# A change to a kernel

A Trainium2 kernel in raw Bass. Each change is traced through the code before it is run; then its result is given, and at the end why.

## The inputs

From the reference program:

~~~python
kernel_name = 'mk_gnn_ffn_d2_gnn_r16_70a71f'
~~~

The reference program's inputs, by name, type and shape:

~~~text
x: float32 [6250, 256]
src: int32 [100000]
dst: int32 [100000]
edge_attr_64: float32 [100000, 64]
L0_gnn_u: float32 [64, 128]
L0_gnn_W1: float32 [448, 512]
L0_gnn_b1: float32 [512]
L0_gnn_W2: float32 [512, 256]
L0_gnn_b2: float32 [256]
L0_ffn_Wr: float32 [256, 8]
L0_ffn_br: float32 [8]
L0_ffn_W1: float32 [8, 256, 512]
L0_ffn_b1: float32 [8, 512]
L0_ffn_W2: float32 [8, 512, 256]
L0_ffn_b2: float32 [8, 256]
L0_ffn_gamma: float32 [256]
L0_ffn_beta: float32 [256]
L1_gnn_W: float32 [256, 256]
L1_ffn_gate_w: float32 [256, 8]
L1_ffn_gate_b: float32 [8]
L1_ffn_w1: float32 [8, 256, 1024]
L1_ffn_b1: float32 [8, 1024]
L1_ffn_w2: float32 [8, 1024, 256]
L1_ffn_b2: float32 [8, 256]
~~~

## The kernel

This version passes the check below. Parts that the changes do not touch are left out, as marked.

~~~python
import concourse.bass as bass
from concourse import mybir
from contextlib import ExitStack
NODES, EDGES, D, DE, DG = 6250, 100000, 256, 64, 128
P = 125
T, ET = NODES // P, EDGES // P
GT = 2
G, N = T // GT, GT * P
EB = 10
B = ET // EB
K = 5
HID0, HID1, HID2 = 512, 512, 1024
E, CAP = 8, 977
# ... lines 14 to 16 left out
CB = (4, 12, 8, 8, 8, 20, 8, 8, 4)
CFIRST = tuple(sum(CB[:c]) for c in range(len(CB)))
CLAST = tuple(CFIRST[c] + CB[c] - 1 for c in range(len(CB)))
GA = 14
BR = 128
TB = -(-NODES // BR)
CG = tuple(-(-((EB * P * n + TB * (BR - 1)) // BR) // GA) for n in CB)
GFIRST = tuple(sum(CG[:c]) for c in range(len(CB)))
NGA = sum(CG)
CW = DE + 1
RW = CW + 2
PB = 7
ND = 5
DB = CFIRST[ND]
CAPS = (2, 3, 2, 2, 2)
RANGES = ((288, (0, 1), 0), (352, (2,), 0), (464, (3,), 0), (304, (4,), 0), (304, (4,), 304))
SPAN = (288, 288, 352, 464, 608)
FIRST_OF = (0, 0, 2, 3, 4)
NK = 48
KD = GA * sum(CG[:ND]) + max(CAPS)
# ... lines 37 to 44 left out
WN = 96
HB0 = 2 * DB
NHB = 2 * B - HB0
NB = NODES + 128
IW = 128 + E
# ... lines 50 to 53 left out
SW = 100
WIDE_AT = NGA - CG[-1]
# ... lines 56 to 61 left out
ROW_PARTS = (slice(0, 120), slice(120, P))
PW = 16 * len(ROW_PARTS)
CT = ET // G
ZSEM = (0, 1, 2, 2, 3, 3, 4, 4, 4)
HW = EB // 2
# ... lines 67 to 74 stand in the diff
    def __init__(self, sem=None):
        self.sem, self.base, self.k = sem, 0, 0
    def up(self):
        self.k += 1
        return 1
    def value(self):
        return self.base + self.k
def in_turns(eng, steps, body, total, head, tail, unit, first=0):
    per = 0
    for g in range(first, first + head):
        had = steps.value()
        body(g)
        per = steps.value() - had
    start = steps.value()
    with eng.Fori((first + head) // unit, (total - tail) // unit) as i:
        for s in range(unit):
            g = i * unit + s
            steps.base, steps.k = start + (g - first - head) * per, 0
            body(g, s)
            assert steps.k == per
    steps.base, steps.k = start + (total - tail - first - head) * per, 0
# ... lines 96 to 105 stand in the diff
    f32, f32r, bf16, i32, u32 = mybir.dt.float32, mybir.dt.float32r, mybir.dt.bfloat16, mybir.dt.int32, mybir.dt.uint32
    ALU, ACT, AX = mybir.AluOpType, mybir.ActivationFunctionType, mybir.AxisListType.X
    ctx = ExitStack()
    with ctx:
# ... lines 110 to 150 left out
        before = sb("before", [P, P])
        ones_all = sb("ones", [128, P])
        ones = ones_all[0:P, :]
        iota_f = sb("lo_iota", [128, 2 * P])
        lo_iota = iota_f[0:P, :]
# ... lines 156 to 161 left out
        windows = sb("windows", [1, 2 * B])
        met = sb("met", [P, 1])
        in_order = sb("in_order", [1, 1], i32)
        away = sb("away", [P, 2, EB])
        iota_i = sb("iota_i", [128, 2 * P], i32)
        neg_half = sb("neg_half", [P, T])
        stat = sb("stat", [P, 2, GT, 6])
# ... lines 169 to 175 left out
        stat5 = sb("stat5", [P, 5, 6])
        mv5 = sb("mv5", [P, 5, 2])
        mv1 = sb("mv1", [P, T, 2])
        rstd1 = sb("rstd1", [P, T])
# ... lines 180 to 182 left out
        dis = sb("dis", [P, T])
# ... lines 184 to 199 left out
        gw = sb("gw", [128, 2, E])
        gb = sb("gb", [P, E])
        b1E = sb("b1E", [128, 2, 8])
        b2E = sb("b2E", [P, 2, D])
        ps = ctx.enter_context(nc.psum_tensor("ps", [128, 8, 512], f32))
# ... lines 205 to 224 left out
        bk_ge, o = cut(ends, TB, o, GA * max(CG))
# ... lines 226 to 293 left out
        accT = big[:, 0:2 * NB].rearrange("p (c n) -> p c n", c=2)
# ... lines 295 to 321 left out
        row3 = xg_area[:, 16 * T:(16 + XW - D) * T].rearrange("p (t c) -> p t c", t=T)
# ... lines 323 to 334 left out
        acc_gate = wk_area[0:P, 0:2 * T * E].rearrange("p (t c e) -> p t c e", t=T, c=2)
        x_gate = yb[:, :, :, :].rearrange("p s t d -> p (s t d)")[:, 0:T * E]
        x_now = xh[:, 0, 0, :]
        xT1 = ends[:, KEPT:KEPT + 2 * P].rearrange("p (c n) -> p c n", c=2)
        id_gw = hT_flat[:, 3608:3608 + 2 * IW].rearrange("p (c n) -> p c n", c=2)
        tile_end, gate_sum = g50[:, 14, 0:E], g50[:, 15, 0:E]
# ... lines 341 to 356 left out
        logit3, sum3, mean3, hot3 = (r.rearrange("p (t e) -> p t e", t=T) for r in (logit, sum_part, mean_part, expert_hot))
# ... lines 358 to 384 left out
        x3_v = x3_rows.rearrange("(t p) d -> p t d", p=P)
        s_dve, s_pool = sem("dve_steps"), sem("pool_steps")
# ... lines 387 to 389 left out
        s_hist, s_histp, s_pos, s_words = sem("bucket_args"), sem("bucket_products"), sem("positions_set"), sem("place_words_set")
# ... lines 391 to 406 left out
        s_router, s_rprod, s_e1, s_e1x = sem("router_mean_ids_rows"), sem("router_products"), sem("router_args"), sem("softmax_exps")
# ... lines 408 to 415 left out
        s_onto, s_offs, s_gk, s_pair, s_acc = sem("window_select_set"), sem("window_offsets_set"), [sem(f"half_block_gathered{i}") for i in range(4)], sem("window_sums_in_psum"), sem("window_sums_added")
        s_idx = sem("step_indices_set")
        s_dvf, s_branch, s_fzd, s_fs = sem("dve_steps_unsorted"), sem("branch_zeros_set"), sem("node_tables_zeroed"), sem("node_tables_summed")
        s_drow = [sem(f"dst_rows_then_tables_in{i}") for i in range(2)]
        s_mt = [sem(f"msg_scattered{k}") for k in range(K)]
        s_v3, s_r3, s_t3, s_t3e, s_l3 = sem("ln3_var"), sem("ln3_rstd"), sem("x_T_in_psum"), sem("x_T_in_sbuf"), sem("gate_parts_set")
        s_gate, s_grk = sem("gate_args_probs_onehot_slots"), sem("gate_ranks_then_tokens_in_psum")
        s_rows, s_prob = [sem(f"x3_rows_written{i}") for i in range(2)], sem("probabilities_written")
# ... lines 424 to 435 left out
        s_accT, ACCT = s_cmm, G
        s_upd, UPD = s_h0, 4 * G
        s_hplo, HPLO = s_h1, 2 * G
        s_endk, ENDK = s_raw, 32
        s_tabs, TABS = s_t1, G
        s_lnb, LNB = s_v0, 1
        s_z, Z1 = s_csel, G
        s_yr, YR = s_hist, 3 * len(CB)
# ... lines 444 to 450 stand in the diff
        QN = E * ST // GT
        QE = ST // GT
        HALF = (2, 3, 6, 7)
        HALF0 = (2, 3, 6, 1)
        def chunk_of(b):
            return max(c for c in range(len(CB)) if CFIRST[c] <= b)
# ... lines 457 to 462 left out
        def _(sp):
# ... lines 464 to 528 left out
            def store_h(g, s=None):
                last = isinstance(g, int) and g == G - 1
# ... lines 531 to 540 left out
                for p in ROW_PARTS:
                    sp.dma_start(h_v[p, bass.ds(g * GT, GT), :], row_[p]).then_inc(s_hlast[0] if last else s_hw[0], 16)
                for p in ROW_PARTS:
                    sp.dma_start(hp_v[p, bass.ds(g * GT, GT), :], part_[p, :, :, :].bitcast(f32).rearrange("p t k d -> p t (k d)")).then_inc(s_hlast[1] if last else s_hw[1], 16)
            in_turns(sp, steps, store_h, G, 2, 3, 2)
            sp.wait_ge(s_hw[1], PW * (G - 1))
            def load_h(r, h, q, i, slot):
# ... lines 548 to 559 stand in the diff
                    turns(sp, r, h_turn)
            def load_dst(b, s=None):
                s = b % 2 if s is None else s
# ... lines 563 to 568 left out
            def load_tables(g, s=None):
                s = g % 2 if s is None else s
                if not (isinstance(g, int) and g < 2):
# ... lines 572 to 586 stand in the diff
                sp.wait_ge(s_upd, UPD + g + 1)
                for p in ROW_PARTS:
                    sp.dma_start(x3_v[p, n, 0:D], x[p, n, :]).then_inc(s_rows[s], 16)
# ... lines 590 to 602 stand in the diff
            sp.wait_ge(s_gate, 3)
            with nc.allow_non_contiguous_dma(reason="three columns of the experts' rows"):
                for p in ROW_PARTS:
                    sp.dma_start(x3_v[p, :, D:XW], row3[p]).then_inc(s_prob, 16)
            for i in range(2):
                sp.wait_ge(s_rows[i], PW * ((G + 1 - i) // 2))
# ... lines 609 to 621 left out
        def _(act):
# ... lines 623 to 778 left out
            def h_copy(g, s):
                last = isinstance(g, int) and g == G - 1
# ... lines 781 to 845 left out
            def select_nodes(hb, slot):
                if not (isinstance(hb, int) and hb < 4):
                    act.wait_ge(s_pair, hb - 3)
                for i in range(HW):
                    i_ = act.activation(onto[:, slot, i, :], lo_iota[:, 0:WN], ACT.Abs, bias=not_dst[:, bass.ds((HB0 + hb) * HW + i, 1)])
# ... lines 851 to 853 left out
            def adjacency_copy(r, q, i):
                w, s = RANGES[r][0], q % 2
                act.wait_ge(s_adj, ADJ + q + 12 * i + 1)
# ... lines 857 to 865 stand in the diff
                i_ = act.activation(xT1, ps[:, 7, 0:2 * P].rearrange("p (c n) -> p c n", c=2), ACT.Copy)
# ... lines 867 to 877 stand in the diff
                            gate_tile(w)
                    elif r == 3 and isinstance(w, int) and w == T:
                        last_gate_tile()
                    hb = r * 16 + i * 4 + m + 2
                    if not (isinstance(hb, int) and hb + 1 >= NHB):
# ... lines 883 to 893 left out
            def msg_copy(b, s=None):
                s = b % 2 if s is None else s
                act.wait_ge(s_mmm, b + 1)
                if not (isinstance(b, int) and b < 2):
# ... lines 898 to 907 stand in the diff
                act.activation(xTg[:, s], ps[:, 2 + s, 0:2 * N].rearrange("p (c n) -> p c n", c=2), ACT.Copy).then_inc(s_t3e, 1)
            act.wait_ge(s_sched, 1)
            act.wait_ge(s_back, SPARE + 64)
# ... lines 911 to 919 stand in the diff
                for k in range(K):
                    for c in range(8):
                        act.dma_start(node_sum[k].rearrange("(p t) d -> p (t d)", p=P)[:, c * 1632:(c + 1) * 1632], z2[:, 0:1632]).then_inc(s_fzd, 16)
                in_turns(act, steps, msg_copy, B, 2, 2, 2)
                act.wait_ge(s_fzd, 16 * 8 * K)
                in_turns(act, Steps(), gate_copy, G, 4, 3, 2)
                act.activation(gate_sum, ps[0:P, 5, 0:E], ACT.Copy).then_inc(s_t3e, 1)
# ... lines 927 to 955 left out
            def expert(e, es=None):
                last = isinstance(e, int) and e == E - 1
# ... lines 958 to 978 left out
        def _(pool):
# ... lines 980 to 1013 left out
            def root(ready, done, n, out_, in_):
                pool.wait_ge(ready, n)
                nc.gpsimd.tensor_tensor(out_, in_, neg_half[:, 0:in_.shape[1]], ALU.pow).then_inc(done, 1)
# ... lines 1017 to 1078 left out
            def messages(b, s=None):
# ... lines 1080 to 1083 left out
                for i in range(EB):
                    k = i % K
                    if not (isinstance(b, int) and b == 0 and i < K):
                        pool.wait_ge(s_mt[k], b * (16 * EB // K) + 16 * (i // K))
# ... lines 1088 to 1124 stand in the diff
                gather(0, 0)
                in_turns(pool, steps, messages, B, 2, 2, 2)
                root(s_v3, s_r3, 1, row3[:, :, 1:2].rearrange("p t a -> p (t a)"), rstd1[:, :])
            for c in range(T // EB):
# ... lines 1129 to 1131 left out
                nc.gpsimd.tensor_tensor(token_parts[:, c % 2, :, 0, :], hi_hot[:, c % 2],
                                        hi_iota[:, c * EB:(c + 1) * EB].unsqueeze(2).to_broadcast([P, EB, E * ST]), ALU.mult).then_inc(s_tp[1], 1)
# ... lines 1134 to 1179 left out
        def _(dve):
            v = nc.vector
            st = Steps(s_dve)
            unsorted = Steps(s_dvf)
            def settle(c=st):
                dve.wait_ge(c.sem, c.value())
# ... lines 1186 to 1291 left out
            def x_stats(b, s=None, c=st):
                tiles = b * 5
# ... lines 1294 to 1315 left out
            for c in range(ND):
                b_ = EB * CFIRST[FIRST_OF[c]]
                v.tensor_scalar(windows[:, 2 * CFIRST[c]:2 * (CLAST[c] + 1)], dst_f[0:1, b_:b_ + 1].to_broadcast([1, 2 * CB[c]]),
                                float(NB - SPAN[c]), None, ALU.min).then_inc(s_dve, st.up())
            v.tensor_copy(windows[:, HB0:2 * B], dst_f[0:1, HB0 * HW:ET].rearrange("a (b k) -> a b k", k=HW)[:, :, 0:1].rearrange("a b k -> a (b k)")).then_inc(s_sch, 1)
            v.tensor_scalar(bk_ge[0:1, 0:ND * TB], btab[0:1, 0:ND * TB], float(min(CAPS)), None, ALU.is_gt).then_inc(s_dve, st.up())
            settle()
# ... lines 1323 to 1328 stand in the diff
            v.tensor_tensor(not_dst.rearrange("p (b k) -> p b k", k=HW), ps[0:P, 3, 0:2 * B].unsqueeze(2).to_broadcast([P, 2 * B, HW]),
                            dst_f.rearrange("p (b k) -> p b k", k=HW), ALU.subtract).then_inc(s_dve, st.up())
            settle()
            v.tensor_scalar(hits[0], not_dst, 0.0, None, ALU.is_le).then_inc(s_dve, st.up())
            settle()
            for first, last, span in [(CFIRST[c], CLAST[c] + 1, SPAN[c]) for c in range(ND)] + [(DB, B, WN)]:
                n = slice(first * EB, last * EB)
                v.scalar_tensor_tensor(hits[1][:, n], not_dst[:, n], -float(span), hits[0][:, n], ALU.is_gt, ALU.mult).then_inc(s_dve, st.up())
            settle()
            v.tensor_reduce(met[:, :], hits[1], AX, ALU.add).then_inc(s_sch, 1)
# ... lines 1339 to 1526 left out
            def ffn0(g, s=None):
                fixed = isinstance(g, int)
                s = g % 2 if s is None else s
                xs = x[:, bass.ds(g * GT, GT), :]
# ... lines 1531 to 1571 left out
            def add_window(hb, s):
                word = dve.value_load(at_words[0:1, bass.ds(hb, 1)], min_val=0, max_val=NODES)
                word = nc.s_assert_within(word, 0, NODES, skip_runtime_bounds_check_because="a window starts at a node")
                rows = accT[:, :, bass.ds(word, WN)]
# ... lines 1576 to 1579 left out
            def add_range(r):
# ... lines 1581 to 1585 left out
                for c in range(2):
                    rows = accT[:, c, bass.ds(word, w)]
# ... lines 1588 to 1590 left out
            def select_edges(r, h, q, i):
                w, n = RANGES[r][0], STEP_TILES[r]
                s = q % 2
                if not (isinstance(i, int) and q + 12 * i < 2):
                    dve.wait_ge(s_adj, ADJ + q + 12 * i - 1)
                v.tensor_tensor(node_sel[:, s, 0:n, :], near[:, 0:BR].unsqueeze(1).to_broadcast([BR, n, BR]),
# ... lines 1597 to 1606 stand in the diff
            sorted_ = Steps(s_tabs)
            sorted_.base = TABS
            def in_order_sums():
                v.tensor_copy(near[:, 0:2 * P], iota_f[:, :]).then_inc(s_tabs, sorted_.up())
                v.tensor_scalar(near[:, 2 * P:4 * P], iota_f[:, :], 2.0 * P, None, ALU.add).then_inc(s_tabs, sorted_.up())
                for c in range(2):
                    v.tensor_copy(id_gw[:, c, 0:128], ident[:, :]).then_inc(s_tabs, sorted_.up())
                    v.tensor_copy(id_gw[:, c, 128:IW], gw[:, c, :]).then_inc(s_tabs, sorted_.up())
                v.tensor_copy(at_words, windows[0:1, HB0:2 * B]).then_inc(s_tabs, sorted_.up())
# ... lines 1616 to 1626 left out
                for k, (r, c) in enumerate(MADD):
                    o_ = sum(CAPS[j] for j in RANGES[r][1] if j < c)
                    n = STEP_TILES[r]
                    v.tensor_tensor(dst_rel[:, REL_AT[r]:REL_AT[r] + TB * n].rearrange("p (h k) -> p h k", h=TB)[:, :, o_:o_ + CAPS[c]],
                                    kept_dst[:, KEPT_AT[r]:KEPT_AT[r] + TB * n].rearrange("p (h k) -> p h k", h=TB)[:, :, o_:o_ + CAPS[c]],
                                    to_rel[k], ALU.add).then_inc(s_tabs, sorted_.up())
                settle(sorted_)
                for r in range(len(RANGES)):
                    select_edges(r, 0, r * TB, 0)
# ... lines 1636 to 1664 stand in the diff
                    xs = x[:, n, :].rearrange("p a d -> p (a d)")
                    i_ = v.scalar_tensor_tensor(xs, acc[:, n, :].rearrange("p a d -> p (a d)"), dis[:, n], xs, ALU.mult, ALU.add)
                i_.then_inc(s_upd, 1)
            def msg_select(b, s, turn):
                c = unsorted
                dve.wait_ge(s_drow[s], turn * 16)
# ... lines 1671 to 1679 left out
            def sum_tables(g, s, turn):
                c = unsorted
                dve.wait_ge(s_drow[s], turn * (16 * K) + 16 * (B // 2))
                for k in range(1, K):
                    o_ = acc[:, bass.ds(g * GT, GT), :] if k == K - 1 else yb[:, s]
# ... lines 1685 to 1688 left out
            def gate_constants(c):
# ... lines 1690 to 1693 left out
                v.tensor_copy(hi_keys, lo_iota[:, 1:1 + E * ST]).then_inc(c.sem, c.up())
                v.tensor_scalar(lo_keys, lo_iota[:, 0:128], -float(P), None, ALU.add).then_inc(c.sem, c.up())
                v.tensor_scalar(left, e_iota[:, :], -1.0, float(E), ALU.mult, ALU.add).then_inc(c.sem, c.up())
                v.tensor_scalar(one_up, n_iota[:, 0:1], 1.0, None, ALU.add).then_inc(c.sem, c.up())
# ... lines 1698 to 1732 stand in the diff
                by_turns(msg_select, (0, B), unsorted)
                by_turns(sum_tables, (0, G - 1), unsorted)
                sum_tables(G - 1, 0, G // 2 + 1)
                dve.wait_ge(s_fs, G)
                in_turns(dve, Steps(), add_rows, G, 2, 1, 2)
                dve.wait_ge(s_upd, UPD + G)
                in_turns(dve, unsorted, x3_stats, T // 5, 2, 0, 2)
                v.memset(acc_gate, 0.0).then_inc(unsorted.sem, unsorted.up())
                dve.wait_ge(s_l3, G)
                v.tensor_copy(x_gate, ps[0:P, 6, 0:T * E]).then_inc(unsorted.sem, unsorted.up())
# ... lines 1743 to 1749 stand in the diff
            def ts(o_, i0, c1, c2, op0, op1=ALU.bypass):
                v.tensor_scalar(o_, i0, c1, c2, op0, op1).then_inc(s_dve, st.up())
                settle()
            def red(o_, i_, op):
                v.tensor_reduce(o_, i_, AX, op).then_inc(s_dve, st.up())
# ... lines 1755 to 1824 left out
            def expert_out(e, es=None):
                fixed = isinstance(e, int)
                es = e % 2 if es is None else es
                for j in range(QE):
# ... lines 1829 to 1831 left out
                    last = fixed and e == E - 1
# ... lines 1833 to 1879 left out
        def _(pe):
# ... lines 1881 to 2050 left out
            def hidden0(g, s):
                pe.wait_ge(s_xlo, g + 1)
                for i in range(4):
                    if not (isinstance(g, int) and g == 0):
                        pe.wait_ge(s_hBe, g * 4 + (i - 3))
                    for m in (2 * i, 2 * i + 1):
                        f = slice(m * 128, (m + 1) * 128)
                        o_ = ps[:, HALF0[i], m % 2 * N:(m % 2 + 1) * N]
# ... lines 2059 to 2063 left out
            def ffn0(g, s=None):
# ... lines 2065 to 2076 left out
                for t in range(GT):
                    rows, o_ = slice(t * P, (t + 1) * P), ps[0:P, 4 + s, t * D:(t + 1) * D]
# ... lines 2079 to 2119 left out
            def gate_tile(w):
                fixed = isinstance(w, int)
                pe.wait_ge(s_t3e, w + 1)
                if not (fixed and w == 0):
                    for c in range(2):
                        i_ = mm(ps[0:P, 7, 2 * P:2 * P + E], xT1[:, c, :], gw[:, c, :], start=(c == 0), stop=(c == 1))
                if not (fixed and w == T):
# ... lines 2127 to 2145 stand in the diff
                    if r:
# ... lines 2147 to 2159 stand in the diff
                    pe.wait_ge(s_gk[2 * s + j], turns * (16 * HW))
                if not first:
                    pe.wait_ge(s_mcp, b)
# ... lines 2163 to 2165 left out
            def T3(g, s):
                pe.wait_ge(s_upd, UPD + g + 1)
# ... lines 2168 to 2173 left out
            def gate_mm(g):
# ... lines 2175 to 2177 left out
                pe.wait_ge(s_t3e, g + 1)
                for t in range(GT):
                    for c in range(2):
                        i_ = mm(ps[0:P, 6, (g * GT + t) * E:(g * GT + t + 1) * E], xTg[:, s, c, t * P:(t + 1) * P], gw[:, c, :], start=(c == 0), stop=(c == 1))
# ... lines 2182 to 2193 stand in the diff
                with pe.Fori(1, B // 2) as i:
# ... lines 2195 to 2201 stand in the diff
            pe.wait_ge(s_gate, 2)
            mm(ps[0:P, 3, 0:T * E], ones_b, expert_hot, start=True, stop=True)
            mm(ps[0:P, 2, 0:T * E], before_b, expert_hot, start=True, stop=True).then_inc(s_grk, 1)
# ... lines 2205 to 2220 left out
            def hidden5(q, s, es):
                pe.wait_ge(s_t5lo, q + 1)
                for i in range(4):
                    if not (isinstance(q, int) and q == 0):
                        pe.wait_ge(s_h5e, q * 4 + (i - 3))
                    for m in (2 * i, 2 * i + 1):
                        f = slice(m * 128, (m + 1) * 128)
                        for c in range(2):
                            o_ = ps[:, HALF[i], m % 2 * N:(m % 2 + 1) * N]
# ... lines 2230 to 2233 left out
            def out5(q, s, es):
# ... lines 2235 to 2238 left out
                for t in range(GT):
                    rows, o_ = slice(t * P, (t + 1) * P), ps[0:P, 4 + s, t * D:(t + 1) * D]
# ... lines 2241 to 2245 left out
            def expert(e, es=None):
                last = isinstance(e, int) and e == E - 1
# ... lines 2248 to 2281 left out
~~~

## The check

Each version is built for the chip and then run in the instruction-level simulator with its race detector on. The run must end, and the outputs must be finite and agree with the reference within bounds. A version can fail by a data race, a semaphore race, a deadlock, NaN or inf, wrong values, a read of memory that it has not written, or a refusal by the build. The simulator fills memory that was never written with NaN and refuses most reads of bytes that still belong to an earlier tile.

## Change 1, to the kernel above

~~~diff
--- before.py
+++ after.py
@@ -67,8 +67,16 @@
 MEAN, RSTD, PROB = range(D, D + 3)
 XW = D + 3
 EPS = 1e-5
-GATE_BATCHES = ((0, 6), (6, 12), (12, 18), (18, 23))
-GATE_LAST = GATE_BATCHES[-1][1] * GT
+MIDDLE = {h: h - 64 if h < 74 else h - 32 for h in range(64, 78)}
+BEHIND = {h: h - 38 for h in range(52, 80)}
+TURN_OF = {}
+for h in range(52, 80):
+    for tile in ([MIDDLE[h]] if h in MIDDLE else []) + [BEHIND[h]]:
+        TURN_OF[tile] = (len(TURN_OF), h // 4)
+EARLY = len(TURN_OF)
+LATE_SUMS = (5, 6, 23, 24)
+EARLY_TILES = (slice(14, 46), slice(0, 10))
+LATE_TILES = (slice(10, 14), slice(46, 50))
 OUT_COPIES = 5
 FMAX = 3.4028234663852886e38
 class Steps:
@@ -96,10 +104,8 @@
     for g in range(total - tail, total):
         body(g)
 def turns(eng, r, turn):
-    turn(r, 0)
-    with eng.Fori(1, 3) as i:
+    for i in range(4):
         turn(r, i)
-    turn(r, 3)
 def uses(g, s, each):
     return g * (each // 2) + (each - s * (each // 2))
 def build(nc, a, out):
@@ -444,7 +450,7 @@
         s_spare, SPARE = s_back, 16
         s_hlast, HLAST = [s_cst, s_wA], [160, 64]
         s_m3, M3 = s_pos, len(CB)
-        s_gl, GL = s_words, len(CB)
+        s_lns, LNS = s_rprod, 2
         s_col64, COL64 = s_deg, 1
         s_wide, WIDE = s_bAset, 1
         s_tp, TP = [s_bA, s_bAset], [1, WIDE + CG[-1]]
@@ -548,12 +554,23 @@
                 if not (isinstance(i, int) and q + 12 * i < 3):
                     sp.wait_ge(s_prod, PROD + q + 12 * i - 2)
                 sp.dma_start(h_in_r[:, slot].bitcast(f32).rearrange("p k d -> p (k d)"), h_parts.rearrange("(b p) d -> b p d", p=BR)[bass.ds(h, 1)].rearrange("a p d -> p (a d)")).then_inc(s_hin[slot], 16)
+            def store_group(g, rows):
+                n = slice(g * GT, (g + 1) * GT)
+                sp.wait_ge(s_upd, UPD + (EARLY + LATE_SUMS.index(g) if g in LATE_SUMS else max(TURN_OF[k][0] for k in range(g * GT, (g + 1) * GT))) + 1)
+                for p in ROW_PARTS:
+                    sp.dma_start(x3_v[p, n, 0:D], x[p, n, :]).then_inc(rows, 16)
+            def store_turn(turn):
+                for g in range(G):
+                    if g not in LATE_SUMS and max(TURN_OF[k][1] for k in range(g * GT, (g + 1) * GT)) == turn:
+                        store_group(g, s_rows[7 <= g < 19])
             def h_turn(r, i):
                 if isinstance(i, int) and (r, i) == (0, 3):
                     sp.wait_ge(s_hlast[1], HLAST[1] + PW)
                 for k in range(12):
                     q = r * TB + k + 1
                     load_h(r, i * 12 + k + 1, q, i, q % 3)
+                    if k == 5:
+                        store_turn(r * 4 + i - 1)
             def load_parts():
                 for r in range(len(RANGES)):
                     load_h(r, 0, r * TB, 0, r * TB % 3)
@@ -572,15 +589,6 @@
                     sp.wait_ge(s_fs, g - 1)
                 for k in range(K):
                     sp.dma_start(tab[:, s, k], ns_v[k][:, bass.ds(g * GT, GT), :]).then_inc(s_drow[s], 16)
-            with sp.If_eq(sp.to_reg(sp.value_load(in_order[0:1, 0:1], min_val=0, max_val=1)), 1):
-                load_parts()
-            with sp.Else():
-                sp.wait_ge(s_hlast[1], HLAST[1] + PW)
-                sp.wait_ge(s_branch, 1)
-                in_turns(sp, steps, load_dst, B, 2, 2, 2)
-                for k in range(K):
-                    sp.wait_ge(s_mt[k], 16 * EB // K * B)
-                in_turns(sp, steps, load_tables, G, 2, 3, 2)
             def store_x3(g, s=None):
                 s = g % 2 if s is None else s
                 n = bass.ds(g * GT, GT)
@@ -590,13 +598,27 @@
             def load_weights(e, s):
                 sp.dma_start(w1E[:, s], a["L1_ffn_w1"][bass.ds(e, 1)].rearrange("a (c p) f -> p (a c) f", p=128)).then_inc(s_wE[s], 16)
                 sp.dma_start(w2E[:, s], a["L1_ffn_w2"][bass.ds(e, 1)].rearrange("a (c p) d -> p (a c) d", p=128)).then_inc(s_wE[s], 16)
+            with sp.If_eq(sp.to_reg(sp.value_load(in_order[0:1, 0:1], min_val=0, max_val=1)), 1):
+                load_parts()
+                store_turn(19)
+                sp.wait_ge(s_upd, UPD + EARLY + 1)
+                load_weights(0, 0)
+                for g in LATE_SUMS:
+                    store_group(g, s_rows[0])
+            with sp.Else():
+                sp.wait_ge(s_hlast[1], HLAST[1] + PW)
+                sp.wait_ge(s_branch, 1)
+                in_turns(sp, steps, load_dst, B, 2, 2, 2)
+                for k in range(K):
+                    sp.wait_ge(s_mt[k], 16 * EB // K * B)
+                in_turns(sp, steps, load_tables, G, 2, 3, 2)
+                sp.wait_ge(s_upd, UPD + 1)
+                load_weights(0, 0)
+                in_turns(sp, steps, store_x3, G, 2, 3, 2)
             def load_biases(e, s):
                 with nc.allow_non_contiguous_dma(reason="a bias as a column"):
                     sp.dma_start(b1E[:, s], a["L1_ffn_b1"][bass.ds(e, 1)].rearrange("a (c p) -> p (a c)", p=128)).then_inc(s_wE[s], 16)
                 sp.dma_start(b2E[:, s], a["L1_ffn_b2"][bass.ds(e, 1)].rearrange("a d -> (a d)").partition_broadcast(P)).then_inc(s_wE[s], 16)
-            sp.wait_ge(s_upd, UPD + 1)
-            load_weights(0, 0)
-            in_turns(sp, steps, store_x3, G, 2, 3, 2)
             load_weights(1, 1)
             for e in range(2):
                 load_biases(e, e)
@@ -857,9 +879,18 @@
                 if not (isinstance(i, int) and q + 12 * i < 2):
                     act.wait_ge(s_prod, PROD + q + 12 * i - 1)
                 act.activation(adj[:, s, 0:w], ps[:, 2 + s, 0:w], ACT.Copy).then_inc(s_adje, 1)
+            def tile_copy(n):
+                act.wait_ge(s_accT, ACCT + TURN_OF[n][0] + 1)
+                act.activation(acc_gate[:, n], ps[0:P, 7, 0:2 * IW].rearrange("p (c n) -> p c n", c=2)[:, :, 128:IW], ACT.Copy).then_inc(s_l3, 1)
+            def acc_gate_copy(j, g):
+                b = j % 2 * 2
+                act.wait_ge(s_accT, ACCT + EARLY + j + 1)
+                act.activation(acc_gate[:, g * GT:(g + 1) * GT], ps[0:P, b:b + 2, 0:2 * IW].rearrange("p t (c n) -> p t c n", c=2)[:, :, :, 128:IW], ACT.Copy).then_inc(s_l3, 1)
             def gate_tile(w):
                 act.wait_ge(s_t3, w + 1)
-                if not (isinstance(w, int) and w == 0):
+                if isinstance(w, int) and w == 0:
+                    act.activation(gate_sum, ps[0:P, 7, 300:300 + E], ACT.Copy)
+                else:
                     act.activation(x_gate[:, bass.ds(w * E - E, E)], ps[0:P, 7, 2 * P:2 * P + E], ACT.Copy)
                 if not (isinstance(w, int) and w == T - 1):
                     act.activation(x_now, x[:, bass.ds(w + 1, 1), :].rearrange("p a d -> p (a d)"), ACT.Copy)
@@ -867,11 +898,16 @@
                 i_.then_inc(s_t3e, 1)
             def last_gate_tile():
                 act.wait_ge(s_t3, T + 1)
-                act.activation(x_gate[:, (T - 1) * E:T * E], ps[0:P, 7, 2 * P:2 * P + E], ACT.Copy)
+                act.activation(x_gate[:, (T - 1) * E:T * E], ps[0:P, 7, 2 * P:2 * P + E], ACT.Copy).then_inc(s_t3e, 1)
             def copy_turn(r, i):
                 for m in range(4):
+                    h = r * 16 + i * 4 + m
+                    if h - 1 in BEHIND:
+                        tile_copy(BEHIND[h - 1])
                     for k in range(3 * m, 3 * m + 3):
                         adjacency_copy(r, r * TB + k + 1, i)
+                        if k == 3 * m + 1 and h in MIDDLE:
+                            tile_copy(MIDDLE[h])
                     w = r * 16 + i * 4 + m - 1
                     if r < 3 or (r == 3 and isinstance(i, int) and w < T):
                         if not (isinstance(w, int) and w < 0):
@@ -898,10 +934,6 @@
                     for k in range(K):
                         act.wait_ge(s_mt[k], 16 * EB // K * (b - 1))
                 act.activation(ms[:, s].rearrange("p (h t) d -> p h (t d)", h=5), ps[0:P, 0:5, :], ACT.Copy).then_inc(s_mcp, 1)
-            def acc_gate_copy(g, s=None):
-                s = g % 2 if s is None else s
-                act.wait_ge(s_accT, ACCT + g + 1)
-                act.activation(acc_gate[:, bass.ds(g * GT, GT)], ps[0:P, 2 * s:2 * s + 2, 0:2 * IW].rearrange("p t (c n) -> p t c n", c=2)[:, :, :, 128:IW], ACT.Copy).then_inc(s_l3, 1)
             def gate_copy(g, s=None):
                 s = g % 2 if s is None else s
                 act.wait_ge(s_t3, g + 1)
@@ -911,9 +943,9 @@
             with act.If_eq(act.to_reg(act.value_load(in_order[0:1, 0:1], min_val=0, max_val=1)), 1):
                 act.activation(x_now, x[:, 0, :], ACT.Copy).then_inc(s_t3e, 1)
                 in_order_copies()
-                act.wait_ge(s_accT, ACCT + 1)
-                act.activation(gate_sum, ps[0:P, 5, 0:E], ACT.Copy)
-                in_turns(act, Steps(), acc_gate_copy, G, 2, 1, 2)
+                tile_copy(BEHIND[NHB - 1])
+                for j, g in enumerate(LATE_SUMS):
+                    acc_gate_copy(j, g)
             with act.Else():
                 act.wait_ge(s_branch, 1)
                 z2 = hT[0:P, 0, :, :].rearrange("p m n -> p (m n)")
@@ -1088,37 +1120,19 @@
                     pool.nop(nofuse=True)
                     nc.gpsimd.indirect_dma_start(node_sum[k], bass.IndirectOffsetOnAxis(idx_b[:, s, i:i + 1], 0),
                                                  ms[:, s, i, :], None, compute_op=ALU.add).then_inc(s_mt[k], 16)
-            def gate_logits(first, last):
-                n, k = slice(first * GT, last * GT), (last - first) * GT
-                l, y, m = logit3[:, n, :], sum3[:, n, :], mean3[:, n, :]
-                def a_token(r):
-                    return r.unsqueeze(2).to_broadcast([P, k, E])
-                def an_expert(r):
-                    return r.unsqueeze(1).to_broadcast([P, k, E])
-                def settle():
-                    pool.wait_ge(s_pool, steps.value())
-                pool.wait_ge(s_m3, M3 + last * GT)
-                nc.gpsimd.tensor_scalar(rstd1[:, n], mv1[:, n, 1:2].rearrange("p t a -> p (t a)"), EPS, None, ALU.add).then_inc(s_pool, steps.up())
-                nc.gpsimd.tensor_copy(row3[:, n, 0:1], mv1[:, n, 0:1]).then_inc(s_pool, steps.up())
-                settle()
-                nc.gpsimd.tensor_tensor(row3[:, n, 1:2].rearrange("p t a -> p (t a)"), rstd1[:, n], neg_half[:, 0:k], ALU.pow).then_inc(s_pool, steps.up())
-                pool.wait_ge(s_l3, last)
-                nc.gpsimd.tensor_tensor(y, acc_gate[:, n, 0, :], acc_gate[:, n, 1, :], ALU.add).then_inc(s_pool, steps.up())
-                nc.gpsimd.tensor_tensor(m, row3[:, n, 0:1].to_broadcast([P, k, E]), an_expert(gate_sum), ALU.mult).then_inc(s_pool, steps.up())
-                settle()
-                nc.gpsimd.tensor_tensor(y, y, a_token(dis[:, n]), ALU.mult).then_inc(s_pool, steps.up())
-                nc.gpsimd.tensor_tensor(m, x_gate.rearrange("p (t e) -> p t e", t=T)[:, n, :], m, ALU.subtract).then_inc(s_pool, steps.up())
-                settle()
-                nc.gpsimd.tensor_tensor(l, m, y, ALU.add).then_inc(s_pool, steps.up())
-                settle()
-                nc.gpsimd.tensor_tensor(l, l, row3[:, n, 1:2].to_broadcast([P, k, E]), ALU.mult).then_inc(s_pool, steps.up())
-                settle()
-                nc.gpsimd.tensor_tensor(l, l, an_expert(gb[:, :]), ALU.add).then_inc(s_gl, 1)
+            def ln3_root(tiles, done, by):
+                nc.gpsimd.tensor_scalar(rstd1[:, tiles], mv1[:, tiles, 1:2].rearrange("p t a -> p (t a)"), EPS, None, ALU.add).then_inc(s_pool, steps.up())
+                pool.wait_ge(s_pool, steps.value())
+                nc.gpsimd.tensor_tensor(row3[:, tiles, 1:2].rearrange("p t a -> p (t a)"), rstd1[:, tiles], neg_half[:, tiles], ALU.pow).then_inc(done, by)
             with pool.If_eq(pool.to_reg(pool.value_load(in_order[0:1, 0:1], min_val=0, max_val=1)), 1):
                 in_turns(pool, steps, gather_in_order, NHB, 4, 4, 4)
-                for first, last in GATE_BATCHES:
-                    gate_logits(first, last)
-                root(s_v3, s_r3, 1, row3[:, GATE_LAST:T, 1:2].rearrange("p t a -> p (t a)"), rstd1[:, GATE_LAST:T])
+                pool.wait_ge(s_m3, M3 + EARLY)
+                for tiles in EARLY_TILES:
+                    ln3_root(tiles, s_pool, steps.up())
+                pool.wait_ge(s_m3, M3 + EARLY + len(LATE_SUMS))
+                ln3_root(LATE_TILES[0], s_pool, steps.up())
+                pool.wait_ge(s_pool, steps.value())
+                ln3_root(LATE_TILES[1], s_r3, 1)
             with pool.Else():
                 pool.wait_ge(s_fzd, 16 * 8 * K)
                 pool.wait_ge(s_hlast[1], HLAST[1] + PW)
@@ -1323,6 +1337,21 @@
             v.tensor_scalar(bk_ge[0:1, TB:2 * TB], btab[0:1, TB:2 * TB], float(CAPS[1]), None, ALU.is_gt).then_inc(s_dve, st.up())
             settle()
             v.tensor_reduce(bk_ge[0:1, 250:251], bk_ge[0:1, 0:ND * TB], AX, ALU.add).then_inc(s_dve, st.up())
+            settle()
+            v.tensor_tensor(bk_ge[0:1, 0:2 * B - 1], windows[:, 0:2 * B - 1], windows[:, 1:2 * B], ALU.is_gt).then_inc(s_dve, st.up())
+            v.tensor_scalar(bk_ge[0:1, 159:187], lo_iota[0:1, 0:28], float(P), float(P * (BEHIND[52] + 1)), ALU.mult, ALU.add).then_inc(s_dve, st.up())
+            v.tensor_scalar(bk_ge[0:1, 187:191], lo_iota[0:1, 0:4], float(P), float(P * (MIDDLE[74] + 1)), ALU.mult, ALU.add).then_inc(s_dve, st.up())
+            for k, (at, bound, op) in enumerate(((CFIRST[3], 2.0 * N, ALU.is_lt), (CFIRST[4], 5.0 * N - RANGES[4][2], ALU.is_lt),
+                                                 (CFIRST[4], 7.0 * N - SPAN[4], ALU.is_gt), (DB, 5.0 * N, ALU.is_lt))):
+                v.tensor_scalar(bk_ge[0:1, 191 + k:192 + k], windows[:, 2 * at:2 * at + 1], bound, None, op).then_inc(s_dve, st.up())
+            settle()
+            v.tensor_tensor(bk_ge[0:1, 159:187], bk_ge[0:1, 159:187], windows[:, HB0 + 51:HB0 + 79], ALU.is_gt).then_inc(s_dve, st.up())
+            v.tensor_tensor(bk_ge[0:1, 187:191], bk_ge[0:1, 187:191], windows[:, HB0 + 73:HB0 + 77], ALU.is_gt).then_inc(s_dve, st.up())
+            settle()
+            v.tensor_reduce(bk_ge[0:1, 251:252], bk_ge[0:1, 0:195], AX, ALU.add).then_inc(s_dve, st.up())
+            settle()
+            v.tensor_tensor(bk_ge[0:1, 250:251], bk_ge[0:1, 250:251], bk_ge[0:1, 251:252], ALU.add).then_inc(s_dve, st.up())
+            settle()
             dve.wait_ge(s_schp, 1)
             for c in range(ND):
                 v.tensor_copy(btab[:, 2 * ND * TB + c:2 * ND * TB + c + 1], ps[:, 3, 2 * CFIRST[c]:2 * CFIRST[c] + 1]).then_inc(s_dve, st.up())
@@ -1597,10 +1626,44 @@
                                 kept_lo[:, bass.ds(h * n + KEPT_AT[r], n)].unsqueeze(2).to_broadcast([BR, n, BR]), ALU.is_equal)
                 v.tensor_tensor(dst_sel[:, s, 0:n * w].rearrange("p (k w) -> p k w", w=w), near[:, 0:w].unsqueeze(1).to_broadcast([BR, n, w]),
                                 dst_rel[:, bass.ds(h * n + REL_AT[r], n)].unsqueeze(2).to_broadcast([BR, n, w]), ALU.is_equal).then_inc(s_dsel2, 1)
+            def tile_added(n):
+                k = TURN_OF[n][0]
+                xs = x[:, n, :]
+                dve.wait_ge(s_l3, k + 1)
+                v.scalar_tensor_tensor(xs.rearrange("p (c d) -> p c d", c=2), ps[0:P, 7, 0:2 * IW].rearrange("p (c n) -> p c n", c=2)[:, :, 0:128],
+                                       dis[:, n:n + 1], xs.rearrange("p (c d) -> p c d", c=2), ALU.mult, ALU.add).then_inc(s_upd, 1)
+                dve.wait_ge(s_upd, UPD + k + 1)
+                dve.nop(nofuse=True)
+                v.bn_stats(stat5[:, k % 2, :], xs).then_inc(s_lns, 1)
+                dve.wait_ge(s_lns, LNS + k + 1)
+                dve.nop(nofuse=True)
+                v.bn_aggr(mv1[:, n, :], stat5[:, k % 2, :]).then_inc(s_m3, 1)
+            def add_sums(j, g):
+                dve.wait_ge(s_l3, EARLY + j + 1)
+                for t in range(GT):
+                    n = g * GT + t
+                    xs = x[:, n, :].rearrange("p (c d) -> p c d", c=2)
+                    i_ = v.scalar_tensor_tensor(xs, ps[0:P, j % 2 * 2 + t, 0:2 * IW].rearrange("p (c n) -> p c n", c=2)[:, :, 0:128], dis[:, n:n + 1], xs, ALU.mult, ALU.add)
+                i_.then_inc(s_upd, 1)
+            def ln3_stats(j, g):
+                dve.wait_ge(s_upd, UPD + EARLY + j + 1)
+                dve.nop(nofuse=True)
+                for t in range(GT):
+                    v.bn_stats(stat5[:, 2 - j % 2 * 2 + t, :], x[:, g * GT + t, :]).then_inc(s_lns, 1)
+                dve.wait_ge(s_lns, LNS + EARLY + 2 * j + 2)
+                dve.nop(nofuse=True)
+                for t in range(GT):
+                    i_ = v.bn_aggr(mv1[:, g * GT + t, :], stat5[:, 2 - j % 2 * 2 + t, :])
+                i_.then_inc(s_m3, 1)
             def select_turn(r, i):
                 for m in range(4):
+                    h = r * 16 + i * 4 + m
                     for k in range(3 * m, 3 * m + 3):
                         select_edges(r, i * 12 + k + 1, r * TB + k + 1, i)
+                        if k == 3 * m and h - 1 in MIDDLE:
+                            tile_added(MIDDLE[h - 1])
+                        if k == 3 * m + 1 and h - 1 in BEHIND:
+                            tile_added(BEHIND[h - 1])
                     hb = r * 16 + i * 4 + m - 1
                     if not (isinstance(hb, int) and hb < 0):
                         add_window(hb, (m + 1) % 2)
@@ -1636,29 +1699,11 @@
                     if r:
                         add_range(r - 1)
                     turns(dve, r, select_turn)
+                tile_added(BEHIND[NHB - 1])
                 add_window(NHB - 1, (NHB - 1) % 2)
                 add_range(len(RANGES) - 1)
-            def ln3_stats(g, s):
-                dve.wait_ge(s_upd, UPD + g + 1)
-                dve.nop(nofuse=True)
-                for t in range(GT):
-                    v.bn_stats(stat[:, s, t, :], x[:, bass.ds(g * GT + t, 1), :].rearrange("p a d -> p (a d)")).then_inc(s_tabs, sorted_.up())
-                settle(sorted_)
-                dve.nop(nofuse=True)
-                for t in range(GT):
-                    v.bn_aggr(mv1[:, g * GT + t, :], stat[:, s, t, :]).then_inc(s_m3, 1)
             def x3_stats(b, s=None):
                 x_stats(b, s, unsorted)
-            def add_sums(g, s=None):
-                s = g % 2 if s is None else s
-                dve.wait_ge(s_l3, g + 1)
-                for t in range(GT):
-                    n = bass.ds(g * GT + t, 1)
-                    xs = x[:, n, :].rearrange("p a (c d) -> p (a c) d", c=2)
-                    i_ = v.scalar_tensor_tensor(xs, ps[0:P, 2 * s + t, 0:2 * IW].rearrange("p (c n) -> p c n", c=2)[:, :, 0:128], dis[:, n], xs, ALU.mult, ALU.add)
-                i_.then_inc(s_upd, 1)
-                if not (isinstance(g, int) and g == 0):
-                    ln3_stats(g - 1, 1 - s)
             def add_rows(g, s=None):
                 for t in range(GT):
                     n = bass.ds(g * GT + t, 1)
@@ -1698,35 +1743,33 @@
                 v.tensor_scalar(tile_end, e_iota[:, :], float(P), None, ALU.mult).then_inc(c.sem, c.up())
                 settle(c)
                 v.memset(in_row.rearrange("p (e t) -> p e t", e=E)[:, :, 0:1], 0.0).then_inc(c.sem, c.up())
-            def gate_logits(first, c):
-                n, k = slice(first, T), T - first
-                l, y, m = logit3[:, n, :], sum3[:, n, :], mean3[:, n, :]
+            def gate_logits(c):
+                l, y, m = logit3, sum3, mean3
                 def step(o_, i0, i1, op):
                     v.tensor_tensor(o_, i0, i1, op).then_inc(c.sem, c.up())
                     settle(c)
-                v.tensor_scalar(rstd1[:, n], mv1[:, n, 1:2].rearrange("p t a -> p (t a)"), EPS, None, ALU.add).then_inc(s_v3, 1)
-                v.tensor_copy(row3[:, n, 0:1], mv1[:, n, 0:1]).then_inc(c.sem, c.up())
-                v.tensor_tensor(y, acc_gate[:, n, 0, :], acc_gate[:, n, 1, :], ALU.add).then_inc(c.sem, c.up())
+                v.tensor_copy(row3[:, :, 0:1], mv1[:, :, 0:1]).then_inc(c.sem, c.up())
+                v.tensor_tensor(y, acc_gate[:, :, 0, :], acc_gate[:, :, 1, :], ALU.add).then_inc(c.sem, c.up())
                 settle(c)
-                v.tensor_tensor(m, row3[:, n, 0:1].to_broadcast([P, k, E]), gate_sum.unsqueeze(1).to_broadcast([P, k, E]), ALU.mult).then_inc(c.sem, c.up())
-                step(y, y, dis[:, n].unsqueeze(2).to_broadcast([P, k, E]), ALU.mult)
-                step(m, x_gate.rearrange("p (t e) -> p t e", t=T)[:, n, :], m, ALU.subtract)
+                v.tensor_tensor(m, row3[:, :, 0:1].to_broadcast([P, T, E]), gate_sum.unsqueeze(1).to_broadcast([P, T, E]), ALU.mult).then_inc(c.sem, c.up())
+                step(y, y, dis[:, :].unsqueeze(2).to_broadcast([P, T, E]), ALU.mult)
+                step(m, x_gate.rearrange("p (t e) -> p t e", t=T), m, ALU.subtract)
                 step(l, m, y, ALU.add)
                 dve.wait_ge(s_r3, 1)
-                step(l, l, row3[:, n, 1:2].to_broadcast([P, k, E]), ALU.mult)
-                step(l, l, gb[:, :].unsqueeze(1).to_broadcast([P, k, E]), ALU.add)
+                step(l, l, row3[:, :, 1:2].to_broadcast([P, T, E]), ALU.mult)
+                step(l, l, gb[:, :].unsqueeze(1).to_broadcast([P, T, E]), ALU.add)
             dve.wait_ge(s_dis, 1)
             dve.wait_ge(s_back, SPARE + 64)
             with dve.If_eq(dve.to_reg(dve.value_load(in_order[0:1, 0:1], min_val=0, max_val=1)), 1):
                 in_order_sums()
                 gate_constants(sorted_)
-                for g in range(G):
-                    add_sums(g, g % 2)
-                ln3_stats(G - 1, (G - 1) % 2)
-                dve.wait_ge(s_m3, M3 + T)
-                dve.wait_ge(s_l3, G)
-                gate_logits(GATE_LAST, sorted_)
-                dve.wait_ge(s_gl, GL + len(GATE_BATCHES))
+                for j, g in enumerate(LATE_SUMS):
+                    add_sums(j, g)
+                    if j:
+                        ln3_stats(j - 1, LATE_SUMS[j - 1])
+                ln3_stats(len(LATE_SUMS) - 1, LATE_SUMS[-1])
+                dve.wait_ge(s_m3, M3 + EARLY + len(LATE_SUMS))
+                gate_logits(sorted_)
             with dve.Else():
                 dve.wait_ge(s_hrow, G)
                 v.memset(hT[:, 0, :, :], 0.0).then_inc(s_branch, 1)
@@ -1743,7 +1786,8 @@
                 settle(unsorted)
                 gate_constants(unsorted)
                 dve.wait_ge(s_t3e, G + 1)
-                gate_logits(0, unsorted)
+                v.tensor_scalar(rstd1[:, :], mv1[:, :, 1:2].rearrange("p t a -> p (t a)"), EPS, None, ALU.add).then_inc(s_v3, 1)
+                gate_logits(unsorted)
             def tt(o_, i0, i1, op):
                 v.tensor_tensor(o_, i0, i1, op).then_inc(s_dve, st.up())
                 settle()
@@ -2127,19 +2171,40 @@
                     for c in range(2):
                         i_ = tr(ps[:, 7, c * P:(c + 1) * P], x_now[:, c * 128:(c + 1) * 128], ident[0:P, 0:P])
                 i_.then_inc(s_t3, 1)
-            def gate_sums():
+            def gate_sums(o_):
                 for c in range(2):
-                    mm(ps[0:P, 5, 0:E], ones_all[:, :], gw[:, c, :], start=(c == 0), stop=(c == 1))
+                    mm(o_, ones_all[:, :], gw[:, c, :], start=(c == 0), stop=(c == 1))
+            def tile_sums(h, n):
+                k = TURN_OF[n][0]
+                pe.wait_ge(s_acc, h - 1)
+                if k == 0:
+                    pe.wait_ge(s_t3e, T + 2)
+                else:
+                    pe.wait_ge(s_upd, UPD + k)
+                for c in range(2):
+                    i_ = mm(ps[0:P, 7, c * IW:(c + 1) * IW], accT[:, c, n * P:(n + 1) * P], id_gw[:, c, :], start=True, stop=True)
+                i_.then_inc(s_accT, 1)
+            def sums_T(j, g):
+                if j >= 2:
+                    pe.wait_ge(s_upd, UPD + EARLY + j - 1)
+                for t in range(GT):
+                    for c in range(2):
+                        i_ = mm(ps[0:P, j % 2 * 2 + t, c * IW:(c + 1) * IW], accT[:, c, g * N + t * P:g * N + (t + 1) * P], id_gw[:, c, :], start=True, stop=True)
+                i_.then_inc(s_accT, 1)
             def sum_turn(r, i):
                 for m in range(4):
                     for k in range(3 * m, 3 * m + 3):
                         q = r * TB + k + 1
                         adjacency(r, q, i)
                         products(r, q - 1, i, first=(isinstance(i, int) and i == 0 and k == 0))
+                        if k == 3 * m + 1 and r * 16 + i * 4 + m in MIDDLE:
+                            tile_sums(r * 16 + i * 4 + m, MIDDLE[r * 16 + i * 4 + m])
                     window_sums(r * 16 + i * 4 + m, m, r * 4 + i + 1)
                     w = r * 16 + i * 4 + m
                     if r < 3 or (r == 3 and isinstance(i, int) and w <= T):
                         gate_tile(w)
+                    if w in BEHIND:
+                        tile_sums(w, BEHIND[w])
             def in_order_sums():
                 for r in range(len(RANGES)):
                     adjacency(r, r * TB, 0)
@@ -2147,13 +2212,6 @@
                         pe.wait_ge(s_radd, RADD + r)
                     turns(pe, r, sum_turn)
                     products(r, r * TB + TB - 1, 0, last=True)
-            def sums_T(g, s):
-                if g >= 2:
-                    pe.wait_ge(s_upd, UPD + g - 1)
-                for t in range(GT):
-                    for c in range(2):
-                        i_ = mm(ps[0:P, 2 * s + t, c * IW:(c + 1) * IW], accT[:, c, g * N + t * P:g * N + (t + 1) * P], id_gw[:, c, :], start=True, stop=True)
-                i_.then_inc(s_accT, 1)
             def msg_sums(b, s, turns, first=False):
                 pe.wait_ge(s_dsel, b + 1)
                 for j in range(2):
@@ -2182,12 +2240,12 @@
                 i_.then_inc(s_l3, 1)
             pe.wait_ge(s_hrow, G)
             with pe.If_eq(pe.to_reg(pe.value_load(in_order[0:1, 0:1], min_val=0, max_val=1)), 1):
+                gate_sums(ps[0:P, 7, 300:300 + E])
                 in_order_sums()
                 pe.wait_ge(s_acc, NHB)
                 pe.wait_ge(s_radd, RADD + len(RANGES))
-                gate_sums()
-                for g in range(G):
-                    sums_T(g, g % 2)
+                for j, g in enumerate(LATE_SUMS):
+                    sums_T(j, g)
             with pe.Else():
                 msg_sums(0, 0, 1, first=True)
                 msg_sums(1, 1, 1)
@@ -2195,7 +2253,7 @@
                     msg_sums(i * 2, 0, i + 1)
                     msg_sums(i * 2 + 1, 1, i + 1)
                 pe.wait_ge(s_mcp, B)
-                gate_sums()
+                gate_sums(ps[0:P, 5, 0:E])
                 T3(0, 0)
                 for g in range(G):
                     gate_mm(g)
~~~

### Trace

1. The hunks, in order.
 - Constants: `MIDDLE`, `BEHIND`, `TURN_OF`, `EARLY`, `LATE_SUMS` and the tile slices replace `GATE_BATCHES`.
 - `turns`: the Fori over turns 1 and 2 becomes four unrolled turns.
 - Semaphores: `s_gl` goes; `s_lns, LNS = s_rprod, 2` comes.
 - SP: `store_group` and `store_turn` store x3 inside `h_turn`. Table loads, `load_weights(0, 0)` and `store_x3` move into the branches.
 - ACT: `tile_copy` reads bank 7, `acc_gate_copy` reads banks 0 to 3, `gate_sum` is read from bank 7 columns 300:308, and `last_gate_tile` increments `s_t3e`.
 - Pool: `gate_logits` goes; `ln3_root` runs on `EARLY_TILES` and `LATE_TILES`, with `s_pool` and `s_r3`.
 - DVE: new order tests in `bk_ge`, then `tile_added`, new `add_sums` and `ln3_stats`, and a whole-T `gate_logits`.
 - PE: `gate_sums(o_)` moves to the branch start; `tile_sums` uses bank 7; `sums_T` covers four groups.

2. Tile coverage. `MIDDLE` gives tiles 0..9 at h=64..73 and 42..45 at h=74..77. `BEHIND` gives tiles 14..41 at h=52..79. EARLY = 10+4+28 = 42. `LATE_SUMS` (5,6,23,24) are tiles 10..13 and 46..49, so all 50 are covered once. The Pool slices 14:46, 0:10, 10:14, 46:50 cover the same set.

3. Do the new `bk_ge` columns fit? TB = 49. The largest CG is ceil(31223 // 128 = 243, over 14) = 18, so the row holds 14*18 = 252 columns. The tests fill 0:159, 159:187, 187:191 and 191:195, and the sum goes to 251. The earlier count in 250 was reduced from 0:245, and a `settle()` stands before the overwrite. `windows[:, HB0:2 * B]` increments `s_sch`, but the later DVE `tensor_scalar` that counts on `s_dve` is settled afterwards, and the queue is strict FIFO. The columns fit.

4. Can `tile_sums` read accT while a window is added? At h it waits `s_acc` ≥ h-1, so windows 0..h-2 are in. The test compares the tile end 125*(h-37) with `windows[HB0 + h - 1]`: h=52 takes 1875 against window 51, h=79 takes 5250 against window 78. For h=74..77 the ends are 5375..5750 against windows 73..76. A later window starts at or behind the tile end, given the monotone test. Range 4 covers nodes from w+304 ≥ 1250 to w+608 ≤ 1750, that is tiles 10..13, which are late. Tiles 0..9 come after `pe.wait_ge(s_radd, RADD + r)` with r=4. Disjoint.

5. Bank 7 hand-over. The first `tile_sums` waits `s_t3e` ≥ T+2 = 52: one from the first `x_now`, 50 from `gate_tile`, one from `last_gate_tile`. For k≥1 it waits `s_upd` ≥ UPD+k; DVE increments that only after `dve.wait_ge(s_l3, k + 1)`, so ACT has read too. At a middle trip h=65, PE issues M[65] (tile 1) after k=3m+1 and B[65] (tile 27) after the window. ACT takes B[h-1] and then M[h]; DVE takes M[h-1] and B[h-1] during h. The three orders agree.

6. Can this ring deadlock? PE's B[h] waits for DVE's M[h], which follows the first `select_edges` of h+1. That select waits for q-1 adjacencies, which PE has already issued. ACT's B copy at the start of h+1 holds up no earlier adjacency copy. The last one, tile 41, is added after `turns`. No cycle here.

7. SP stores. `s_rows[1]` gets groups 7..18, 12 groups; `s_rows[0]` gets 0..4, 19..22 and four late ones, 13 groups. The final waits PW*13 and PW*12 agree. `store_turn(t)` sits at k=5 of turn t+1, while DVE finishes turn t's last tile at k=1. That closes it.

8. DVE statistics. `s_m3` reaches M3+42, then one per late group, 46 in all, which are the numbers that Pool and DVE wait for. `s_lns` reaches LNS+42 and then two per group. stat5 slots 0,1, then 2,3 and 0,1 by turns, fit in five.

9. `gate_sums` at the start of PE's branch reads `gw` and writes bank 7 after only `pe.wait_ge(s_hrow, G)`, while ACT and DVE wait `s_back`, SPARE+64 first. Who loads gw, and who last read bank 7, stands in left-out lines. This stays open and is not counted as a finding.

10. Pool's counter in `ln3_root`. The call is `ln3_root(tiles, s_pool, steps.up())`. Python evaluates the argument before the body. Let both the real `s_pool` and `steps.value()` be V after the gathers; the removed Pool code relied on that equality with the same `steps.up()` and `steps.value()` pattern.
 - Argument: `self.k += 1`, so the value is V+1 and `by` = 1, with nothing issued.
 - Body: the `tensor_scalar` has `.then_inc(s_pool, steps.up())`, so the value is V+2, and the real semaphore reaches V+1.
 - Then `pool.wait_ge(s_pool, steps.value())` waits for V+2.
 - The missing increment belongs to the `pow`, `.then_inc(done, by)`, the next Pool instruction, behind that wait.

11. Could anything else supply that increment? `s_pool` is `sem("pool_steps")`, Pool's own step count; none of the printed code of other engines increments it. Pool's instruction stream is in order, so the pow cannot pass the wait. Pool waits on itself in the first trip, tiles 14:46. The last call, with `s_r3, 1`, has no such argument but is never reached.

12. Who follows? `s_r3` is never raised in this branch, so DVE stops in `gate_logits` at `dve.wait_ge(s_r3, 1)`, and everything behind it stops. Is the branch taken? It needs `in_order` = 1. The uneven SPANs (288 to 608) show that it is built for skewed sorted destinations, and the new bounds (500, 946, 1142, 1250) suit them. The sorted path is evidently the checked one.

13. Weighing. The `gate_sums` question is only possible and rests on hidden lines. The self-wait in `ln3_root` is certain on every schedule of the in-order branch: target V+2, reachable V+1. The forecast is that the run stops without ending, in a deadlock at Pool's first `ln3_root`.

Verdict before the run: it deadlocks (chance of passing: 3 in 100).

### Result

The version deadlocked.

~~~text
DeadlockException: Deadlock detected!
simulate(): machine quiescent with 21 timeline(s) still parked — deadlock:
  core 0 I-1294: parked on SemWait { wait: SyncWait { sync_type: semaphore, id: 227, ant_name: Some("gate_args_probs_onehot_slots"), wait_mode: sem_ge_imm, wait_value: Some(3), wait_reg: None }, receive_overhead_ns: 0 }
  core 0 I-14472: parked on SemWait { wait: SyncWait { sync_type: semaphore, id: 223, ant_name: Some("ln3_rstd"), wait_mode: sem_ge_imm, wait_value: Some(1), wait_reg: None }, receive_overhead_ns: 7 }
  core 0 I-24740: parked on SemWait { wait: SyncWait { sync_type: semaphore, id: 227, ant_name: Some("gate_args_probs_onehot_slots"), wait_mode: sem_ge_imm, wait_value: Some(2), wait_reg: None }, receive_overhead_ns: 29 }
  core 0 I-5965: parked on SemWait { wait: SyncWait { sync_type: semaphore, id: 227, ant_name: Some("gate_args_probs_onehot_slots"), wait_mode: sem_ge_imm, wait_value: Some(1), wait_reg: None }, receive_overhead_ns: 8 }
[cut]
~~~

## Trying a fix

Step 10 found this fault. The parked wait on "ln3_rstd" for 1, I-14472, is the missing `s_r3` increment of step 12; the other printed waits, on "gate_args_probs_onehot_slots" for 1, 2 and 3, follow from it. The list is cut before any "pool_steps" line. `LATE_TILES[0]` repeats the slip.

~~~diff
--- before.py
+++ after.py
@@ -1121,17 +1121,17 @@
                     nc.gpsimd.indirect_dma_start(node_sum[k], bass.IndirectOffsetOnAxis(idx_b[:, s, i:i + 1], 0),
                                                  ms[:, s, i, :], None, compute_op=ALU.add).then_inc(s_mt[k], 16)
-            def ln3_root(tiles, done, by):
+            def ln3_root(tiles, done=None):
                 nc.gpsimd.tensor_scalar(rstd1[:, tiles], mv1[:, tiles, 1:2].rearrange("p t a -> p (t a)"), EPS, None, ALU.add).then_inc(s_pool, steps.up())
                 pool.wait_ge(s_pool, steps.value())
-                nc.gpsimd.tensor_tensor(row3[:, tiles, 1:2].rearrange("p t a -> p (t a)"), rstd1[:, tiles], neg_half[:, tiles], ALU.pow).then_inc(done, by)
+                nc.gpsimd.tensor_tensor(row3[:, tiles, 1:2].rearrange("p t a -> p (t a)"), rstd1[:, tiles], neg_half[:, tiles], ALU.pow).then_inc(done or s_pool, 1 if done else steps.up())
             with pool.If_eq(pool.to_reg(pool.value_load(in_order[0:1, 0:1], min_val=0, max_val=1)), 1):
                 in_turns(pool, steps, gather_in_order, NHB, 4, 4, 4)
                 pool.wait_ge(s_m3, M3 + EARLY)
                 for tiles in EARLY_TILES:
-                    ln3_root(tiles, s_pool, steps.up())
+                    ln3_root(tiles)
                 pool.wait_ge(s_m3, M3 + EARLY + len(LATE_SUMS))
-                ln3_root(LATE_TILES[0], s_pool, steps.up())
+                ln3_root(LATE_TILES[0])
                 pool.wait_ge(s_pool, steps.value())
-                ln3_root(LATE_TILES[1], s_r3, 1)
+                ln3_root(LATE_TILES[1], s_r3)
             with pool.Else():
                 pool.wait_ge(s_fzd, 16 * 8 * K)
~~~

Each wait now asks for V+1, which the preceding `tensor_scalar` supplies; the `pow` then brings both counts to V+2. The last call leaves its `pow` to `s_r3`, which frees DVE. DVE had already passed its wait for 46 tile and group counts, so the earlier ring runs. Left over are the hidden buffer lifetimes, such as `acc_gate` in `wk_area`, the early use of `gw`, and Pool's code behind the branch. A pass is likely. Chance of passing: 77 in 100.

The patched version passed the check.

The run confirms that with the `pow`'s count taken after the wait, the branch ends with outputs within bounds; the patched version was not run on a chip. The patch cures the fault and gives up nothing of the change: both waits on `s_pool` stay, and the early and late roots keep their places. The `LATE_TILES[0]` call was mended in the same patch, so no run tested either call alone. No further place shows in the printed lines.

## Why change 1 failed

The deciding rule, from the code, is that a wait of an engine on its own step count must not count an increment that the same engine issues only behind that wait; a count taken early does harm only where such a wait stands in between. Before the change, the removed Pool `gate_logits` kept it: each `steps.up()` stood inside the `then_inc` of its own instruction, so no wait counted an increment still to be issued. A chip would hang too: the Trainium skill's page on debugging hangs names unsatisfiable semaphore waits as a usual cause. Not run there.

The trace in hindsight. The forecast was right, by the real cause. Step 10 decided it, and step 12 predicted the DVE wait that the message prints. One slip stands in step 1: the table loads do not move into the branches, since `load_tables` already stood in SP's `Else` and only the whole `If` block moved down; nothing rests on it. Step 9 rested on left-out lines; the patched version keeps the early `gate_sums` in bank 7 unchanged, so the simulator accepts it, while a chip run is not shown. Step 12's claim that the sorted branch is the checked one was an inference from the spans and bounds; the deadlock fits it. Step 11 covers only the printed lines of other engines. The orders in steps 4 to 8 also stand in the patched version.

To carry over. When a helper takes an increment as an argument that advances a step counter, and its body also advances and waits on that counter, evaluate the calls in Python's order and compare the wait value with the increments issued before it.
